# A change to a kernel

A Trainium2 kernel in raw Bass. Each change is traced through the code before it is run; then its result is given, and at the end why.

## The inputs

The reference program's inputs, by name, type and shape:

~~~text
x: float32 [8, 512, 1024]
cond_2048: float32 [8, 1024]
L0_cond_Wq: float32 [16, 512, 32]
L0_cond_Wk: float32 [16, 512, 32]
L0_cond_Wv: float32 [16, 512, 32]
L0_cond_Wo: float32 [512, 512]
L1_cond_coupling: float32 [1024, 1024]
L1_cond_bias: float32 [1024]
~~~

## The kernel

This version passes the check below.

~~~python
import concourse.bass as bass
from concourse import mybir
from contextlib import ExitStack
import struct
F32 = mybir.dt.float32
F16 = mybir.dt.float16
I32 = mybir.dt.int32
ALU = mybir.AluOpType
ACT = mybir.ActivationFunctionType
AX = mybir.AxisListType
P = 128
B = 8
T = 512
N = 1024
NC = N // P
KT = T // P
DK = 32
VROW = 2 * DK
COLS = NC * B
BANK = 512
NBANK = 8
HALVES = N // BANK
TILES = BANK // P
MASKED = -1e30
DT, EPS, ALPHA, BETA, CLAMP = 0.01, 0.08, 0.7, 0.8, 20.0
SHIFT = ALPHA / BETA
STAGES = 4
STEPS = T
RISE = DT / 2 * EPS
STEP = [DT / 2, DT / 2, DT, DT / 6]
THIRD = 5592405 / 2 ** 24
G1 = [1 - BETA * RISE, 1.0, 0.0]
G2 = [1 - BETA * RISE * G1[0], -BETA * RISE * G1[1], 1.0]
G3 = [1 - 2 * BETA * RISE * G2[0], -2 * BETA * RISE * G2[1], -2 * BETA * RISE * G2[2]]
P_SUM = [(k == 0) + 2 * G1[k] + 2 * G2[k] + G3[k] for k in range(3)]
Q_SUM = [-DT * RISE * G2[0], 1 - DT * RISE * G2[1], 2 - DT * RISE * G2[2]]
def single(x):
    return struct.unpack("f", struct.pack("f", x))[0]
CURVE = single(-STEP[3] / 3)
OFFSET = single((STEP[3] + THIRD) / CURVE)
Q_STEP = [single(THIRD * Q_SUM[1]), single(Q_SUM[2] / Q_SUM[1])]
Q_KEPT = 1 - THIRD - Q_STEP[0] - Q_STEP[0] * Q_STEP[1] - (CURVE * OFFSET - STEP[3] - THIRD)
P_ALL = 1 + P_SUM[1] + P_SUM[2]
Y_PART = single(1 + DT * RISE * G1[1])
CHUNKS = [(0, 3), (3, 8)]
NCH = len(CHUNKS)
ORDER = [(0, 0), (0, 1), (1, 0), (1, 1)]
PARTS = 2
FIRST, REST = range(PARTS)
SQ = 32
STRIPS = P // SQ
ROWS = PARTS * B
PE_STAGES = 2
UNROLLED = 2
TANH_EXP = 12
TANH_SCALE = 2.0 ** TANH_EXP
COUP_EXP = 14
UNIT_EXP = TANH_EXP + COUP_EXP
FORECASTS = [1.0, 1.5, 2.0]
DRIVE_LOADS = 8
MATRICES = 4
FILLED = MATRICES + 8
STORE_STEPS = 32
def build(nc, x, x_pt, cond, cond_p, wq, wk, wv, wo, coupling_t, bias_p, out_pt):
    ctx = ExitStack()
    with ctx:
        def sb(name, shape, dt=F32):
            return ctx.enter_context(nc.sbuf_tensor(name, shape, dt))
        def sem(name):
            return ctx.enter_context(nc.semaphore(name))
        drive = sb("drive", [P, T + 3, COLS])
        steps = drive[:, 1:1 + T, :]
        drive_cols = drive[:, :, :].rearrange("p t c -> p (t c)")
        coup = sb("coup", [P, NC, PARTS, STRIPS, NC, SQ], F16)
        tanh_parts = sb("tanh_parts", [P, 2, NC, ROWS], F16)
        xb = sb("xb", [P, KT, N])
        w_qkv = sb("w_qkv", [P, KT, 3 * DK])
        q_aug = sb("q_aug", [P, N])
        k_aug = sb("k_aug", [P, N])
        head_t = sb("head_t", [P, BANK])
        wo_sum = sb("wo_sum", [P, T])
        mask_v = sb("mask_v", [P, N])
        mask_bc = mask_v[0:DK + 1, :]
        v_t = mask_v[VROW:VROW + DK, :]
        v_sb = sb("v_sb", [P, NC, DK])
        stack_sum = v_sb[:, 0:STRIPS, :]
        probs = sb("probs", [P, 2, N])
        probs_t = sb("probs_t", [P, NC, BANK])
        neg_max = sb("neg_max", [P, NC])
        row_sum = sb("row_sum", [P, NC])
        inv_sum = sb("inv_sum", [P, NC])
        row_scale = sb("row_scale", [P, NC])
        ident = sb("ident", [P, P])
        stack = sb("stack", [P, P // DK, DK])
        ones_row = sb("ones_row", [1, P])
        col_max = sb("col_max", [P, NC])
        all_max = sb("all_max", [P, 1])
        top = sb("top", [1, 1])
        power = sb("power", [P, 1])
        inv_power = sb("inv_power", [P, 1])
        coup_scale = sb("coup_scale", [P, 1])
        cond_sb = sb("cond_sb", [P, NC, B])
        bias_sb = sb("bias_sb", [P, NC])
        xb_cols = xb[:, :, :].rearrange("p c n -> p (c n)")
        turned_sums = xb_cols[:, 0:NC * SQ].rearrange("p (c r) -> p c r", r=SQ)
        states = iter(range(NC * SQ, KT * N, COLS))
        def state():
            first = next(states)
            return xb_cols[:, first:first + COLS]
        units = state()
        unit = units[:, 0:len(FORECASTS)]
        inv_unit = units[:, 4:5]
        bounds = units[:, 8:12]
        q_st = [state() for s in range(STAGES)]
        q_raw = state()
        tanh_sb = state()
        square = state()
        square0 = state()
        cubic = state()
        base = state()
        z = state()
        z2 = state()
        z3 = state()
        z_first_part = state()
        forecast = state()
        drive_step = state()
        less_q = state()
        tanh_hat = state()
        p_st = state()
        p_raw = state()
        bias_b = state()
        drive_b = [state() for k in range(2)]
        drive_p = state()
        g0 = state()
        y = state()
        y_less = state()
        q_share = state()
        q_part = state()
        q_sum = [state() for k in range(3)]
        p_sum = [state() for k in range(4)]
        z_rest = state()
        ps = ctx.enter_context(nc.psum_tensor("ps", [P, NBANK, BANK], F32))
        score_ps = [ps[:, 0:2, :].rearrange("p a n -> p (a n)"), ps[:, 2:4, :].rearrange("p a n -> p (a n)")]
        turn_ps = [ps[:, 4, :], ps[:, 5, :]]
        head_ps = [ps[:, 6, :], ps[:, 2, :]]
        out_ps = [ps[:, 7, :], ps[:, 6, :]]
        wo_ps = ps[:, 6, :]
        qkv_ps = score_ps[0]
        small_ps = ps[:, 7, :]
        coup_loaded = [sem(f"coup_loaded{c}") for c in range(NC)]
        consts_loaded = sem("consts_loaded")
        wo_loaded = sem("wo_loaded")
        drive_loaded = sem("drive_loaded")
        x_loaded = sem("x_loaded")
        mask_loaded = sem("mask_loaded")
        stored = sem("stored")
        pool_ready = sem("pool_ready")
        stack_ready = sem("stack_ready")
        wo_summed = sem("wo_summed")
        wo_ready = sem("wo_ready")
        maxes_ready = sem("maxes_ready")
        max_turned = sem("max_turned")
        top_ready = sem("top_ready")
        max_spread = sem("max_spread")
        scale_ready = sem("scale_ready")
        unit_ready = sem("unit_ready")
        coup_high = sem("coup_high")
        coup_low = sem("coup_low")
        setup = sem("setup")
        qkv_done = sem("qkv_done")
        q_ready = sem("q_ready")
        k_ready = sem("k_ready")
        v_copied = sem("v_copied")
        mask_row_ready = sem("mask_row_ready")
        v_turned = sem("v_turned")
        v_ready = sem("v_ready")
        scores_done = sem("scores_done")
        max_ready = sem("max_ready")
        probs_ready = sem("probs_ready")
        turned = [sem("turned0"), sem("turned1")]
        turned_copied = [sem("turned_copied0"), sem("turned_copied1")]
        head_done = sem("head_done")
        head_ready = sem("head_ready")
        inv_ready = sem("inv_ready")
        row_scale_ready = sem("row_scale_ready")
        out_done = sem("out_done")
        out_added = sem("out_added")
        product_done = [sem(f"product_done{j}") for j in range(NCH)]
        product_turned = [sem(f"product_turned{j}") for j in range(NCH)]
        q_next = [sem(f"q_next{j}") for j in range(NCH)]
        tanh_ready = [sem(f"tanh_ready{j}") for j in range(NCH)]
        parts_ready = [sem(f"parts_ready{j}") for j in range(NCH)]
        start_ready = sem("start_ready")
        start_done = sem("start_done")
        start_hat = sem("start_hat")
        start_turned = sem("start_turned")
        forecast_ready = sem("forecast_ready")
        hat_ready = sem("hat_ready")
        square_ready = sem("square_ready")
        cubic_ready = sem("cubic_ready")
        q_share_ready = sem("q_share_ready")
        z_ready = sem("z_ready")
        q_part_ready = sem("q_part_ready")
        side_ready = sem("side_ready")
        traced = sem("traced")
        def cols(t, blocks):
            return t[:, B * blocks[0]:B * blocks[1]]
        def by_block(t, blocks):
            return cols(t, blocks).rearrange("p (c b) -> p c b", b=B)
        def product(stage, j):
            w = CHUNKS[j][1] - CHUNKS[j][0]
            return ps[:, NCH * (stage % 2) + j, 0:w * SQ]
        def turned_sum(j, part):
            return turned_sums[:, CHUNKS[j][0]:CHUNKS[j][1], B * part:B * (part + 1)]
        def first_sums():
            return turned_sums[:, :, B * FIRST:B * (FIRST + 1)]
        def all_blocks(t):
            return t.rearrange("p (c b) -> p c b", b=B)
        def tanh_part(parity, j, part):
            return tanh_parts[:, parity, CHUNKS[j][0]:CHUNKS[j][1], B * part:B * (part + 1)]
        def coup_stage(c):
            first = T - (NC - c) * N // COLS
            return steps[:, first:first + N // COLS, :].rearrange("p t c -> p (t c)")
        def coup_strip(c, g):
            return coup_stage(c).rearrange("p (c g i) -> p g c i", g=STRIPS, i=SQ)[:, g, :, :]
        def wait_if_any(engine, semaphore, count):
            if not (isinstance(count, int) and count == 0):
                engine.wait_ge(semaphore, count)
        block = ctx.enter_context(nc.Block())
        @block.sync
        def _(sp):
            for i, w in enumerate((wq, wk, wv)):
                sp.dma_start(w_qkv[:, :, DK * i:DK * (i + 1)],
                             w.rearrange("(c p) d -> p c d", p=P)).then_inc(consts_loaded, 16)
            sp.dma_start(cond_sb[:, :, :], cond_p).then_inc(consts_loaded, 16)
            sp.dma_start(bias_sb[:, :], bias_p).then_inc(consts_loaded, 16)
            def load(b):
                wait_if_any(sp, qkv_done, b)
                sp.dma_start(xb[:, :, :], x[bass.ds(b, 1), :, :].rearrange("o (c p) n -> p (o c) n", p=P))\
                  .then_inc(x_loaded, 16)
                wait_if_any(sp, k_ready, b)
                wait_if_any(sp, mask_row_ready, b)
                sp.dma_start(mask_bc[:, :], cond[bass.ds(b, 1), :].broadcast_to([DK + 1, N]))\
                  .then_inc(mask_loaded, 16)
            load(0)
            for c in range(NC):
                sp.dma_start(coup_stage(c), coupling_t[P * c:P * (c + 1), :]).then_inc(coup_loaded[c], 16)
            for i in range(DRIVE_LOADS):
                if i == DRIVE_LOADS - DRIVE_LOADS // 4:
                    sp.wait_ge(coup_high, NC)
                    sp.wait_ge(coup_low, NC)
                s = slice(i * T // DRIVE_LOADS, (i + 1) * T // DRIVE_LOADS)
                sp.dma_start(steps[:, s, :], x_pt[:, s, :]).then_inc(drive_loaded, 16)
            with sp.Fori(1, B) as b:
                load(b)
            with sp.Fori(0, T // STORE_STEPS) as i:
                sp.wait_ge(traced, i * STORE_STEPS + (1 + STORE_STEPS))
                sp.dma_start(out_pt[:, bass.ds(i * STORE_STEPS, STORE_STEPS), :],
                             steps[:, bass.ds(i * STORE_STEPS, STORE_STEPS), :]).then_inc(stored, 16)
            sp.wait_ge(stored, 16 * (T // STORE_STEPS))
        @block.gpsimd
        def _(pool):
            nc.gpsimd.memset(ident[:, :], 0.0).then_inc(pool_ready, 1)
            pool.wait_ge(pool_ready, 1)
            nc.gpsimd.memset(stack[:, :, :], 0.0).then_inc(pool_ready, 1)
            pool.wait_ge(pool_ready, 2)
            nc.gpsimd.affine_select(out=ident[:, :], in_=ident[:, :], compare_op=ALU.not_equal, fill=1.0,
                                    base=0, pattern=[[-1, P]], channel_multiplier=1).then_inc(pool_ready, 1)
            pool.wait_ge(pool_ready, 3)
            nc.gpsimd.affine_select(out=stack[:, :, :], in_=stack[:, :, :], compare_op=ALU.not_equal,
                                    fill=1.0, base=0, pattern=[[-DK, P // DK], [-1, DK]],
                                    channel_multiplier=1).then_inc(pool_ready, 1)
            fills = [(wo_sum[:, :], 0.0), (ones_row[:, :], 1.0), (head_t[:, :], 0.0),
                     (q_aug[:, :], 0.0), (k_aug[:, :], 0.0), (q_aug[DK:DK + 1, :], 1.0),
                     (drive[:, 0, :], 0.0), (drive[:, 1 + T:3 + T, :], 0.0)]
            for i, (buffer, value) in enumerate(fills):
                pool.wait_ge(pool_ready, 4 + i)
                nc.gpsimd.memset(buffer, value).then_inc(pool_ready, 1)
        @block.scalar
        def _(act):
            act.dma_start(probs[:, :, :].rearrange("p a (c n) -> p (a c) n", n=T),
                          wo.rearrange("(c p) n -> p c n", p=P)).then_inc(wo_loaded, 16)
            def copy_turned(b, t):
                act.wait_ge(turned[1], b * NC + (t + 1))
                q0 = P * (t % TILES)
                if t % TILES == 0:
                    wait_if_any(act, head_done, b * HALVES + t // TILES)
                nc.scalar.activation(probs_t[:, 4:8, q0:q0 + P],
                                     turn_ps[1].rearrange("p (k q) -> p k q", q=P), ACT.Copy)\
                  .then_inc(turned_copied[1], 1)
            def copy_q_v(b):
                act.wait_ge(qkv_done, b + 1)
                nc.scalar.activation(q_aug[0:DK, :], qkv_ps[0:DK, :], ACT.Copy).then_inc(q_ready, 1)
                nc.scalar.activation(v_t[:, :], qkv_ps[2 * DK:3 * DK, :], ACT.Copy).then_inc(v_copied, 1)
            def copy_head(b, half):
                act.wait_ge(head_done, b * HALVES + (half + 1))
                wait_if_any(act, out_done, b * NC + TILES * half)
                nc.scalar.activation(head_t[:, :], head_ps[half], ACT.Copy).then_inc(head_ready, 1)
            def attend(b, more):
                for t in range(NC):
                    act.wait_ge(max_ready, b * NC + (t + 1))
                    if t < 2:
                        wait_if_any(act, turned[1], b * NC)
                    else:
                        act.wait_ge(turned[1], b * NC + (t - 1))
                    nc.scalar.activation(probs[:, t % 2, :], score_ps[t % 2], ACT.Exp,
                                         bias=neg_max[:, t:t + 1],
                                         accum_out=row_sum[:, t:t + 1]).then_inc(probs_ready, 1)
                    if t == TILES + 1:
                        copy_head(b, 0)
                    if t >= 1:
                        copy_turned(b, t - 1)
                if more:
                    copy_q_v(b + 1)
                copy_turned(b, NC - 1)
                copy_head(b, 1)
            act.wait_ge(pool_ready, FILLED)
            copy_q_v(0)
            act.wait_ge(scale_ready, 1)
            for c in range(NC):
                for g in range(STRIPS):
                    last = nc.scalar.activation(coup[:, c, 0, g, :, :], coup_strip(c, g), ACT.Copy,
                                                scale=coup_scale[:, 0:1])
                last.then_inc(coup_high, 1)
            attend(0, True)
            with act.Fori(1, B - 1) as b:
                attend(b, True)
            attend(B - 1, False)
            def tanh(q, j, count):
                act.wait_ge(q_next[j], count)
                nc.scalar.activation(cols(tanh_sb, CHUNKS[j]), cols(q, CHUNKS[j]), ACT.Tanh, scale=unit_of[1.0])\
                  .then_inc(tanh_ready[j], 1)
            def first_part_as_now(parity, j, count):
                act.wait_ge(tanh_ready[j], count)
                nc.scalar.activation(tanh_part(parity, j, FIRST), by_block(tanh_sb, CHUNKS[j]), ACT.Copy,
                                     scale=TANH_SCALE).then_inc(parts_ready[j], 1)
            def forecast_tanh(factor, forecasts, made):
                act.wait_ge(parts_ready[NCH - 1], act.snap(made * PARTS))
                act.wait_ge(forecast_ready, forecasts)
                nc.scalar.activation(tanh_hat[:, :], forecast[:, :], ACT.Tanh, scale=unit_of[factor])\
                  .then_inc(hat_ready, 1)
            def first_part_from_forecast(parity, forecasts, made):
                act.wait_ge(hat_ready, forecasts)
                act.wait_ge(parts_ready[NCH - 1], act.snap(made * PARTS))
                for j in range(NCH):
                    nc.scalar.activation(tanh_part(parity, j, FIRST), by_block(tanh_hat, CHUNKS[j]), ACT.Copy,
                                         scale=TANH_SCALE).then_inc(parts_ready[j], 1)
            unit_of = {}
            act.wait_ge(unit_ready, 1)
            for i, factor in enumerate(FORECASTS):
                unit_of[factor] = act.alloc_register(f"unit{i}")
                act.load(unit_of[factor], unit[0:1, i:i + 1].bitcast(I32))
            for j in range(NCH):
                tanh(q_st[0], j, 1)
            for j in range(NCH):
                act.wait_ge(tanh_ready[j], 1)
                nc.scalar.activation(tanh_part(1, j, FIRST), by_block(tanh_sb, CHUNKS[j]), ACT.Copy,
                                     scale=TANH_SCALE).then_inc(start_ready, 1)
            for j in range(NCH):
                first_part_as_now(0, j, 1)
            nc.scalar.activation(square[:, :], q_st[0][:, :], ACT.Square, scale=unit_of[1.0]).then_inc(square_ready, 1)
            nc.scalar.activation(tanh_hat[:, :], q_st[0][:, :], ACT.Tanh, scale=unit_of[1.0]).then_inc(start_hat, 1)
            act.wait_ge(start_hat, 1)
            act.wait_ge(start_done, 1)
            act.wait_ge(parts_ready[NCH - 1], PARTS)
            for j in range(NCH):
                nc.scalar.activation(tanh_part(1, j, FIRST), by_block(tanh_hat, CHUNKS[j]), ACT.Copy,
                                     scale=TANH_SCALE).then_inc(parts_ready[j], 1)
            with act.Fori(1, 1 + STAGES * STEPS, STAGES * UNROLLED) as now:
                for u in range(STAGES * UNROLLED):
                    s = u % STAGES
                    following = (s + 1) % STAGES
                    parity = following % 2
                    made = act.snap(now + 1)
                    q = q_st[following] if following else q_raw
                    for j in range(NCH):
                        tanh(q, j, made)
                    if following == 0:
                        act.wait_ge(side_ready, now)
                    nc.scalar.activation(square[:, :], q_st[following][:, :], ACT.Square, scale=unit_of[1.0]).then_inc(square_ready, 1)
                    if following % 2 == 1:
                        forecast_tanh(2.0 if following == 1 else 1.5, act.snap(made >> 1), made)
                    first_part_from_forecast(1 - parity, act.snap(made >> 1), made)
                    if s == 0:
                        nc.scalar.activation(q_share[:, :], q_st[0][:, :], ACT.Copy, scale=Q_KEPT)\
                          .then_inc(q_share_ready, STAGES)
                        nc.scalar.activation(q_part[:, :], q_st[1][:, :], ACT.Copy, scale=1 - Y_PART)\
                          .then_inc(q_part_ready, STAGES)
                    now = made
        @block.tensor
        def _(pe):
            pe.wait_ge(stack_ready, 1)
            pe.wait_ge(wo_loaded, 16)
            wo_rows = probs[:, :, :].rearrange("p a (c n) -> p (a c) n", n=T)
            for c in range(KT):
                last = nc.tensor.matmul(wo_ps, stack_sum[:, :, :].rearrange("p g d -> p (g d)"), wo_rows[:, c, :],
                                        start=(c == 0), stop=(c == KT - 1))
            last.then_inc(wo_summed, 1)
            def scores(b, t):
                if t == 1:
                    wait_if_any(pe, probs_ready, b * NC)
                    wait_if_any(pe, head_ready, b * HALVES)
                if t >= 2:
                    pe.wait_ge(probs_ready, b * NC + (t - 1))
                for h in range(HALVES):
                    last = nc.tensor.matmul(score_ps[t % 2][:, BANK * h:BANK * (h + 1)],
                                            q_aug[:, P * t:P * (t + 1)], k_aug[:, BANK * h:BANK * (h + 1)],
                                            start=True, stop=True)
                last.then_inc(scores_done, 1)
            def turn(b, t):
                pe.wait_ge(probs_ready, b * NC + (t + 1))
                for h in range(2):
                    if t == 0 and h == 0:
                        pe.wait_ge(v_ready, b + 1)
                    elif t == 0:
                        wait_if_any(pe, turned_copied[h], b * NC)
                    else:
                        pe.wait_ge(turned_copied[h], b * NC + t)
                    for k in range(4):
                        kb = 4 * h + k
                        last = nc.tensor.transpose(turn_ps[h][:, P * k:P * (k + 1)],
                                                   probs[:, t % 2, P * kb:P * (kb + 1)], ident[:, :])
                    last.then_inc(turned[h], 1)
            def head(b, half):
                for h in range(2):
                    pe.wait_ge(turned_copied[h], b * NC + TILES * (half + 1))
                if half == 0:
                    wait_if_any(pe, out_added, b * NC)
                for k in range(NC):
                    g = k % STRIPS
                    last = nc.tensor.matmul(head_ps[half][DK * g:DK * (g + 1), :], v_sb[:, k, :], probs_t[:, k, :],
                                            start=(k < STRIPS), stop=(k >= NC - STRIPS),
                                            tile_position=(0, DK * g), skip_group_check=True)
                last.then_inc(head_done, 1)
            def output(done, t):
                pe.wait_ge(head_ready, done * HALVES + (t // TILES + 1))
                if t >= 2:
                    pe.wait_ge(out_added, done * NC + (t - 1))
                q0 = P * (t % TILES)
                nc.tensor.matmul(out_ps[t % 2], head_t[:, q0:q0 + P], wo_sum[:, :], start=True, stop=True)\
                  .then_inc(out_done, 1)
            def project(b):
                pe.wait_ge(x_loaded, b * 16 + 16)
                if not isinstance(b, int) or b > 0:
                    pe.wait_ge(probs_ready, b * NC - 1)
                for h in range(HALVES):
                    for c in range(KT):
                        last = nc.tensor.matmul(qkv_ps[0:3 * DK, BANK * h:BANK * (h + 1)], w_qkv[:, c, :],
                                                xb[:, c, BANK * h:BANK * (h + 1)],
                                                start=(c == 0), stop=(c == KT - 1))
                last.then_inc(qkv_done, 1)
            def attend(b, more):
                pe.wait_ge(v_copied, b + 1)
                wait_if_any(pe, turned_copied[0], b * NC)
                pe.wait_ge(q_ready, b + 1)
                pe.wait_ge(k_ready, b + 1)
                pe.wait_ge(mask_row_ready, b + 1)
                scores(b, 0)
                for c in range(NC):
                    last = nc.tensor.transpose(turn_ps[0][:, DK * c:DK * (c + 1)],
                                               v_t[:, P * c:P * (c + 1)],
                                               ident[VROW:VROW + DK, VROW:VROW + DK])
                last.then_inc(v_turned, 1)
                for t in range(1, NC):
                    scores(b, t)
                    if t == TILES + 1:
                        head(b, 0)
                    turn(b, t - 1)
                    if t <= TILES and not (isinstance(b, int) and b == 0):
                        output(b - 1, TILES + t - 1)
                    if t > TILES + 1:
                        output(b, t - TILES - 2)
                if more:
                    project(b + 1)
                turn(b, NC - 1)
                for t in range(2, TILES):
                    output(b, t)
                head(b, 1)
            pe.wait_ge(consts_loaded, 16 * 5)
            project(0)
            pe.wait_ge(maxes_ready, 2)
            pe.wait_ge(pool_ready, FILLED)
            nc.tensor.transpose(small_ps[0:1, 0:P], all_max[:, :], ident[:, :]).then_inc(max_turned, 1)
            pe.wait_ge(top_ready, 1)
            nc.tensor.matmul(small_ps[:, 0:1], ones_row[:, :], top[:, :], start=True, stop=True)\
              .then_inc(max_spread, 1)
            pe.wait_ge(wo_ready, 1)
            attend(0, True)
            with pe.Fori(1, B - 1) as b:
                attend(b, True)
            attend(B - 1, False)
            for t in range(TILES, NC):
                output(B - 1, t)
            def products(s, kj, j, begins, ends):
                n0, n1 = CHUNKS[j]
                for k in range(*CHUNKS[kj]):
                    for part in range(PARTS):
                        for g in range(STRIPS):
                            last = nc.tensor.matmul(
                                product(s, j)[SQ * g:SQ * g + ROWS, :],
                                tanh_parts[:, s % 2, k, :],
                                coup[:, k, part, g, n0:n1, :].rearrange("p c i -> p (c i)"),
                                start=begins and k == CHUNKS[kj][0] and part == 0,
                                stop=ends and k == CHUNKS[kj][1] - 1 and part == PARTS - 1,
                                tile_position=(0, SQ * g), skip_group_check=True)
                return last
            pe.wait_ge(start_ready, NCH + 1)
            for kj, j in ORDER:
                last = products(1, kj, j, kj == 0, kj == NCH - 1)
            last.then_inc(start_done, 1)
            with pe.Fori(PARTS, PARTS * (1 + STAGES * STEPS), PARTS * PE_STAGES) as parts:
                for s in range(PE_STAGES):
                    seen = [False] * NCH
                    left = [NCH] * NCH
                    for place, (kj, j) in enumerate(ORDER):
                        if not seen[kj]:
                            pe.wait_ge(parts_ready[kj], parts)
                            seen[kj] = True
                        left[j] -= 1
                        last = products(s, kj, j, left[j] == NCH - 1, left[j] == 0)
                        if left[j] == 0:
                            last.then_inc(product_done[j], 1)
                        if place == len(ORDER) // 2:
                            after = pe.snap(parts + PARTS)
                    parts = after
        @block.vector
        def _(dve):
            V = nc.vector
            def axpy(out, a, factor, c, op1=ALU.add):
                return V.scalar_tensor_tensor(out=out, in0=a, scalar=factor, in1=c, op0=ALU.mult, op1=op1)
            dve.wait_ge(pool_ready, MATRICES)
            for g in range(STRIPS):
                last = V.tensor_reduce(stack_sum[:, g, :], stack[:, :, :].rearrange("p i d -> p d i"), AX.X, ALU.add)
            last.then_inc(stack_ready, 1)
            dve.wait_ge(wo_summed, 1)
            dve.wait_ge(pool_ready, MATRICES + 1)
            V.tensor_copy(wo_sum[:, :], wo_ps).then_inc(wo_ready, 1)
            def row_max(b, t):
                dve.wait_ge(scores_done, b * NC + (t + 1))
                V.tensor_reduce(neg_max[:, t:t + 1], score_ps[t % 2], AX.X, ALU.max, negate=True)\
                 .then_inc(max_ready, 1)
            def copy_turned_low(b, t):
                dve.wait_ge(turned[0], b * NC + (t + 1))
                q0 = P * (t % TILES)
                if t % TILES == 0:
                    wait_if_any(dve, head_done, b * HALVES + t // TILES)
                V.tensor_copy(probs_t[:, 0:4, q0:q0 + P], turn_ps[0].rearrange("p (k q) -> p k q", q=P))\
                 .then_inc(turned_copied[0], 1)
            def scale_rows(b, half):
                r = slice(TILES * half, TILES * (half + 1))
                dve.wait_ge(probs_ready, b * NC + TILES * (half + 1))
                V.reciprocal(inv_sum[:, r], row_sum[:, r]).then_inc(inv_ready, 1)
                dve.wait_ge(inv_ready, b * HALVES + (half + 1))
                V.tensor_tensor(row_scale[:, r].rearrange("p (c o) -> p c o", o=1),
                                inv_sum[:, r].rearrange("p (c o) -> p c o", o=1),
                                cond_sb[:, r, bass.ds(b, 1)], ALU.mult).then_inc(row_scale_ready, 1)
            def add_output(done, t):
                dve.wait_ge(out_done, done * NC + (t + 1))
                dve.wait_ge(row_scale_ready, done * HALVES + (t // TILES + 1))
                column = steps[:, :, bass.ds(done + B * t, 1)].rearrange("p t o -> p (t o)")
                axpy(column, out_ps[t % 2], row_scale[:, t:t + 1], column).then_inc(out_added, 1)
            dve.wait_ge(consts_loaded, 16 * 5)
            dve.wait_ge(pool_ready, FILLED)
            def scale_k(b):
                dve.wait_ge(qkv_done, b + 1)
                dve.wait_ge(mask_loaded, b * 16 + 16)
                axpy(k_aug[0:DK, :], qkv_ps[DK:2 * DK, :], DK ** -0.5, mask_bc[0:DK, :], ALU.mult)\
                    .then_inc(k_ready, 1)
                V.tensor_scalar(k_aug[DK:DK + 1, :], mask_bc[DK:DK + 1, :], -MASKED, MASKED, ALU.mult, ALU.add)\
                 .then_inc(mask_row_ready, 1)
            def attend(b, more):
                dve.wait_ge(v_turned, b + 1)
                V.tensor_copy(v_sb[:, :, :].rearrange("p c d -> p (c d)"), turn_ps[0][:, 0:NC * DK])\
                 .then_inc(v_ready, 1)
                for t in range(NC):
                    row_max(b, t)
                    if t >= 1:
                        copy_turned_low(b, t - 1)
                    if 1 <= t <= TILES and not (isinstance(b, int) and b == 0):
                        add_output(b - 1, TILES + t - 1)
                    if t == TILES + 1:
                        scale_rows(b, 0)
                    if t > TILES + 1:
                        if isinstance(b, int) and b == 0:
                            dve.wait_ge(drive_loaded, 16 * DRIVE_LOADS)
                        add_output(b, t - TILES - 2)
                if more:
                    scale_k(b + 1)
                copy_turned_low(b, NC - 1)
                for t in range(2, TILES):
                    add_output(b, t)
                scale_rows(b, 1)
            for c in range(NC):
                dve.wait_ge(coup_loaded[c], 16)
                last = V.tensor_reduce(col_max[:, c:c + 1], coup_stage(c), AX.X, ALU.max,
                                       apply_absolute_value=True)
            last.then_inc(maxes_ready, 1)
            dve.wait_ge(maxes_ready, 1)
            V.tensor_reduce(all_max[:, :], col_max[:, :], AX.X, ALU.max).then_inc(maxes_ready, 1)
            scale_k(0)
            dve.wait_ge(max_turned, 1)
            V.tensor_reduce(top[:, :], small_ps[0:1, 0:P], AX.X, ALU.max).then_inc(top_ready, 1)
            dve.wait_ge(max_spread, 1)
            V.tensor_scalar(all_max[:, :], small_ps[:, 0:1], 2.0 ** -64, 2.0 ** 100, ALU.max, ALU.min)\
             .then_inc(setup, 1)
            dve.wait_ge(setup, 1)
            V.tensor_scalar(power[:, :].bitcast(I32), all_max[:, :].bitcast(I32), 0x7f800000, None,
                            ALU.bitwise_and).then_inc(setup, 1)
            dve.wait_ge(setup, 2)
            V.reciprocal(inv_power[:, :], power[:, :]).then_inc(setup, 1)
            dve.wait_ge(setup, 3)
            V.tensor_scalar(coup_scale[:, :], inv_power[:, :], 2.0 ** COUP_EXP, None, ALU.mult)\
             .then_inc(scale_ready, 1)
            dve.wait_ge(scale_ready, 1)
            for c in range(NC):
                dve.wait_ge(coup_high, c + 1)
                for g in range(STRIPS):
                    last = V.scalar_tensor_tensor(out=coup[:, c, 1, g, :, :], in0=coup_strip(c, g),
                                                  scalar=coup_scale[:, 0:1], in1=coup[:, c, 0, g, :, :],
                                                  op0=ALU.mult, op1=ALU.subtract)
                last.then_inc(coup_low, 1)
            attend(0, True)
            with dve.Fori(1, B - 1) as b:
                attend(b, True)
            attend(B - 1, False)
            for t in range(TILES, NC):
                add_output(B - 1, t)
            for i, factor in enumerate(FORECASTS):
                last = V.tensor_scalar(unit[:, i:i + 1], power[:, :], factor * 2.0 ** -UNIT_EXP, None, ALU.mult)
            last.then_inc(unit_ready, 1)
            last = V.tensor_scalar(inv_unit[:, :], inv_power[:, :], 2.0 ** UNIT_EXP, None, ALU.mult)
            for i, bound in enumerate([-CLAMP, CLAMP, -CLAMP - SHIFT, CLAMP - SHIFT]):
                last = V.tensor_scalar(bounds[:, i:i + 1], inv_power[:, :], 2.0 ** UNIT_EXP, single(bound),
                                       ALU.mult, ALU.mult)
            last.then_inc(setup, 1)
            V.memset(ps[:, 0:2 * NCH, :].rearrange("p a n -> p (a n)"), 0.0)
            V.memset(tanh_parts[:, 1, :, B * REST:B * (REST + 1)], 0.0).then_inc(start_ready, 1)
            dve.wait_ge(setup, 4)
            V.tensor_scalar(q_st[0][:, :], cond_sb[:, :, :].rearrange("p c b -> p (c b)"), inv_unit[:, 0:1], None,
                            ALU.mult)
            V.tensor_scalar(p_st[:, :], cond_sb[:, :, :].rearrange("p c b -> p (c b)"), -SHIFT, inv_unit[:, 0:1],
                            ALU.add, ALU.mult)
            V.memset(z[:, :], 0.0).then_inc(setup, 1)
            dve.wait_ge(setup, 5)
            for c in range(NC):
                last = V.tensor_scalar(cols(y, (c, c + 1)), cols(z, (c, c + 1)), bias_sb[:, c:c + 1],
                                       -SHIFT, ALU.add, ALU.add)
            last.then_inc(setup, 1)
            dve.wait_ge(setup, 6)
            for j in range(NCH):
                V.engine_nop().then_inc(q_next[j], 1)
            V.tensor_scalar(bias_b[:, :], y[:, :], inv_unit[:, 0:1], None, ALU.mult).then_inc(setup, 1)
            dve.wait_ge(setup, 7)
            axpy(drive_b[1][:, :], steps[:, 1, :], inv_unit[:, 0:1], bias_b[:, :])
            axpy(drive_b[0][:, :], steps[:, 0, :], inv_unit[:, 0:1], bias_b[:, :]).then_inc(setup, 1)
            dve.wait_ge(setup, 8)
            V.tensor_tensor(drive_p[:, :], drive_b[0][:, :], p_st[:, :], ALU.subtract).then_inc(setup, 1)
            def turn_product(s, j, now):
                dve.wait_ge(product_done[j], now)
                V.transpose(turned_sums[:, CHUNKS[j][0]:CHUNKS[j][1], :].rearrange("p c r -> p (c r)"),
                            product(s, j)).then_inc(product_turned[j], 1)
            def q_of(s, j, now):
                dve.wait_ge(product_turned[j], now)
                out = q_st[s + 1] if s + 1 < STAGES else q_raw
                axpy(by_block(out, CHUNKS[j]), turned_sum(j, REST), STEP[s],
                     by_block(base, CHUNKS[j])).then_inc(q_next[j], 1)
            def rest_of(parity, j, made):
                dve.wait_ge(tanh_ready[j], made)
                axpy(tanh_part(parity, j, REST), by_block(tanh_sb, CHUNKS[j]), TANH_SCALE,
                     tanh_part(1 - parity, j, FIRST), ALU.subtract).then_inc(parts_ready[j], 1)
            def cubic_of(stage, made):
                dve.wait_ge(square_ready, made)
                V.scalar_tensor_tensor(out=cubic[:, :], in0=square[:, :], scalar=-3.0 if stage < 3 else OFFSET,
                                       in1=q_st[stage][:, :], op0=ALU.add, op1=ALU.mult)\
                 .then_inc(cubic_ready, 1)
            def base_of(stage, made):
                dve.wait_ge(cubic_ready, made)
                axpy(base[:, :], cubic[:, :], -STEP[stage] / 3 if stage < 3 else CURVE, z_first_part[:, :])
            def with_first_part(stage, out, z_of_stage, made):
                dve.wait_ge(z_ready, made)
                return axpy(all_blocks(out), first_sums(), STEP[stage], all_blocks(z_of_stage))
            def z_of_first():
                return axpy(z[:, :], drive_p[:, :], DT / 2, q_st[0][:, :]).then_inc(z_ready, 1)
            def z_of_second():
                axpy(z2[:, :], g0[:, :], -DT / 2 * RISE, z[:, :]).then_inc(z_ready, 1)
            def y_of():
                axpy(y[:, :], drive_p[:, :], DT / Y_PART, q_st[0][:, :]).then_inc(side_ready, 1)
            def y_less_g0():
                axpy(y_less[:, :], g0[:, :], -DT * RISE * G1[0] / Y_PART, y[:, :])
            def z_of_third(now):
                dve.wait_ge(q_part_ready, now)
                axpy(z3[:, :], y_less[:, :], Y_PART, q_part[:, :]).then_inc(z_ready, 1)
            def q_sum_g0():
                axpy(q_sum[0][:, :], g0[:, :], Q_SUM[0] / (DT / 2), drive_p[:, :])
            def q_sum_r1():
                axpy(q_sum[1][:, :], q_sum[0][:, :], DT / 2 / Q_SUM[1], q_st[1][:, :]).then_inc(side_ready, 1)
            def q_sum_r2(now):
                dve.wait_ge(side_ready, now)
                axpy(q_sum[2][:, :], q_st[2][:, :], Q_STEP[1], q_sum[1][:, :])
            def z_without_last(now):
                dve.wait_ge(q_share_ready, now)
                axpy(z_rest[:, :], q_sum[2][:, :], Q_STEP[0], q_share[:, :]).then_inc(z_ready, 1)
            def forecast_third(made):
                dve.wait_ge(q_next[NCH - 1], made)
                axpy(forecast[:, :], q_st[0][:, :], -0.5, q_st[1][:, :]).then_inc(forecast_ready, 1)
            def drive_step_of(now_at):
                V.tensor_tensor(drive_step[:, :], drive_b[1 - now_at][:, :], drive_b[now_at][:, :], ALU.subtract)
            def less_q_of():
                axpy(less_q[:, :], drive_step[:, :], DT, q_st[0][:, :], ALU.subtract)
            def forecast_first(made):
                dve.wait_ge(q_next[NCH - 1], made)
                axpy(forecast[:, :], less_q[:, :], 1 / 3, q_st[3][:, :]).then_inc(forecast_ready, 1)
            def g0_of():
                axpy(g0[:, :], p_st[:, :], -BETA, q_st[0][:, :])
            def p_sum_g0():
                axpy(p_sum[0][:, :], g0[:, :], P_SUM[0] / P_ALL, q_st[0][:, :], ALU.subtract)
            def p_sum_r1():
                axpy(p_sum[1][:, :], q_st[1][:, :], P_SUM[1] / P_ALL, p_sum[0][:, :])
            def p_sum_q2():
                axpy(p_sum[2][:, :], q_st[2][:, :], P_SUM[2] / P_ALL, p_sum[1][:, :])
            def p_sum_q3(made):
                dve.wait_ge(q_next[NCH - 1], made)
                axpy(p_sum[3][:, :], q_st[3][:, :], 1 / P_ALL, p_sum[2][:, :]).then_inc(side_ready, 1)
            def p_next(now):
                dve.wait_ge(side_ready, now)
                axpy(p_raw[:, :], p_sum[3][:, :], DT / 6 * EPS * P_ALL, p_st[:, :])
            def clip_p():
                V.tensor_scalar(p_st[:, :], p_raw[:, :], bounds[:, 2:3], bounds[:, 3:4], ALU.max, ALU.min)
            def look_ahead(into, at):
                axpy(drive_b[into][:, :], drive_cols[:, bass.ds(at, COLS)], inv_unit[:, 0:1], bias_b[:, :])
            def drive_less_p(now_at):
                V.tensor_tensor(drive_p[:, :], drive_b[now_at][:, :], p_st[:, :], ALU.subtract)
            def clip_q(made):
                dve.wait_ge(q_next[NCH - 1], made)
                V.tensor_scalar(q_st[0][:, :], q_raw[:, :], bounds[:, 0:1], bounds[:, 1:2], ALU.max, ALU.min)\
                 .then_inc(side_ready, 1)
            def trace(at):
                at = drive_cols[:, bass.ds(at, COLS)]
                axpy(at, q_st[0][:, :], unit[:, 0:1], at).then_inc(traced, 1)
            dve.wait_ge(setup, 9)
            z_of_first()
            for j in range(NCH):
                dve.wait_ge(start_ready, NCH + 1)
                rest_of(0, j, 1)
            cubic_of(0, 1)
            dve.wait_ge(start_done, 1)
            for j in range(NCH):
                last = V.transpose(turned_sums[:, CHUNKS[j][0]:CHUNKS[j][1], :].rearrange("p c r -> p (c r)"),
                                   product(1, j))
            last.then_inc(start_turned, 1)
            dve.wait_ge(start_turned, 1)
            with_first_part(0, z_first_part, z, 1).then_inc(setup, 1)
            dve.wait_ge(setup, 10)
            base_of(0, 1)
            axpy(g0[:, :], p_st[:, :], -BETA, q_st[0][:, :]).then_inc(setup, 1)
            dve.wait_ge(setup, 11)
            drive_step_of(0)
            def until_rest(s, now_at, now):
                following = (s + 1) % STAGES
                parity = following % 2
                made = after(now)
                turn_product(s, 0, now)
                if s == 0:
                    y_of()
                if s == 1:
                    trace((now - 2) * (COLS // STAGES))
                if s == 2:
                    p_sum_q2()
                if s == 3:
                    look_ahead(now_at, (now + 2 * STAGES) * (COLS // STAGES))
                q_of(s, 0, now)
                if s == 0:
                    z_of_second()
                if s == 1:
                    z_of_third(now)
                if s == 2:
                    z_without_last(now)
                if s == 3:
                    clip_p()
                turn_product(s, 1, now)
                rest_of(parity, 0, made)
                q_of(s, 1, now)
                if s == 0:
                    y_less_g0()
                    q_sum_g0()
                if s == 1:
                    q_sum_r1()
                if s == 2:
                    p_sum_q3(made)
                if s == 3:
                    drive_less_p(1 - now_at)
                    clip_q(made)
                rest_of(parity, 1, made)
                if s == 0:
                    forecast_third(made)
                    with_first_part(1, z_first_part, z2, made)
                return made
            def after_rest(s, now_at, made):
                if s == 0:
                    cubic_of(1, made)
                    p_sum_g0()
                    base_of(1, made)
                if s == 1:
                    with_first_part(2, z_first_part, z3, made)
                    p_sum_r1()
                    cubic_of(2, made)
                    q_sum_r2(made - 1)
                    base_of(2, made)
                    less_q_of()
                if s == 2:
                    forecast_first(made)
                    with_first_part(3, z_first_part, z_rest, made)
                    cubic_of(3, made)
                    p_next(made - 1)
                    base_of(3, made)
                if s == 3:
                    dve.wait_ge(side_ready, made - 1)
                    z_of_first()
                    g0_of()
                    with_first_part(0, z_first_part, z, made)
                    cubic_of(0, made)
                    drive_step_of(1 - now_at)
                    base_of(0, made)
            def after(now):
                return now + 1 if isinstance(now, int) else dve.snap(now + 1)
            def stage(s, now_at, now):
                made = until_rest(s, now_at, now)
                after_rest(s, now_at, made)
                return made
            between = [((u + 1) % STAGES, (u + 1) // STAGES % 2) for u in range(STAGES * UNROLLED - 1)]
            made = until_rest(0, 0, 1)
            with dve.Fori(2, 2 + STAGES * (STEPS - UNROLLED), STAGES * UNROLLED) as now:
                after_rest(0, 0, now)
                for s, now_at in between:
                    now = stage(s, now_at, now)
                until_rest(0, 0, now)
            now = 2 + STAGES * (STEPS - UNROLLED)
            after_rest(0, 0, now)
            for s, now_at in between:
                now = stage(s, now_at, now)
            trace(STEPS * COLS)
def kernel(x, cond_2048, L0_cond_Wq, L0_cond_Wk, L0_cond_Wv, L0_cond_Wo, L1_cond_coupling, L1_cond_bias):
    import numpy as np
    import concourse.bacc as bacc
    from concourse.bass_utils import run_bass_kernel_spmd
    x, cond, coupling, bias = (np.asarray(a) for a in (x, cond_2048, L1_cond_coupling, L1_cond_bias))
    arrays = {
        "x": x,
        "x_pt": x.reshape(B, T, NC, P).transpose(3, 1, 2, 0).reshape(P, T, COLS),
        "cond": cond,
        "cond_p": cond.reshape(B, NC, P).transpose(2, 1, 0),
        "wq": np.asarray(L0_cond_Wq)[1],
        "wk": np.asarray(L0_cond_Wk)[1],
        "wv": np.asarray(L0_cond_Wv)[1],
        "wo": np.asarray(L0_cond_Wo),
        "coupling_t": coupling.T,
        "bias_p": bias.reshape(NC, P).T,
    }
    arrays = {k: np.ascontiguousarray(a) for k, a in arrays.items()}
    nc = bacc.Bacc("TRN2", target_bir_lowering=False, num_devices=1,
                   dynamic_dma_scratch_size=1024)
    args = [nc.dram_tensor(f"in_{k}", a.shape, mybir.dt.from_np(a.dtype), kind="ExternalInput").ap()
            for k, a in arrays.items()]
    out = nc.dram_tensor("out_pt", (P, T, COLS), F32, kind="ExternalOutput").ap()
    build(nc, *args, out)
    r = run_bass_kernel_spmd(nc, [{f"in_{k}": a for k, a in arrays.items()}], core_ids=[0])
    got = np.asarray(r.results[0]["out_pt"])
    return np.ascontiguousarray(got.reshape(P, T, NC, B).transpose(3, 1, 2, 0).reshape(B, T, N))
~~~

## The check

Each version is built for the chip and then run in the instruction-level simulator with its race detector on. The run must end, and the outputs must be finite and agree with the reference within bounds. A version can fail by a data race, a semaphore race, a deadlock, NaN or inf, wrong values, a read of memory that it has not written, or a refusal by the build. The simulator fills memory that was never written with NaN and refuses most reads of bytes that still belong to an earlier tile.

## Change 1, to the kernel above

~~~diff
--- before.py
+++ after.py
@@ -622,9 +622,6 @@
             attend(0, True)
             with dve.Fori(1, B - 1) as b:
                 attend(b, True)
-            attend(B - 1, False)
-            for t in range(TILES, NC):
-                add_output(B - 1, t)
             for i, factor in enumerate(FORECASTS):
                 last = V.tensor_scalar(unit[:, i:i + 1], power[:, :], factor * 2.0 ** -UNIT_EXP, None, ALU.mult)
             last.then_inc(unit_ready, 1)
@@ -633,8 +630,7 @@
                 last = V.tensor_scalar(bounds[:, i:i + 1], inv_power[:, :], 2.0 ** UNIT_EXP, single(bound),
                                        ALU.mult, ALU.mult)
             last.then_inc(setup, 1)
-            V.memset(ps[:, 0:2 * NCH, :].rearrange("p a n -> p (a n)"), 0.0)
-            V.memset(tanh_parts[:, 1, :, B * REST:B * (REST + 1)], 0.0).then_inc(start_ready, 1)
+            V.memset(tanh_parts[:, 1, :, B * REST:B * (REST + 1)], 0.0)
             dve.wait_ge(setup, 4)
             V.tensor_scalar(q_st[0][:, :], cond_sb[:, :, :].rearrange("p c b -> p (c b)"), inv_unit[:, 0:1], None,
                             ALU.mult)
@@ -650,7 +646,15 @@
             for j in range(NCH):
                 V.engine_nop().then_inc(q_next[j], 1)
             V.tensor_scalar(bias_b[:, :], y[:, :], inv_unit[:, 0:1], None, ALU.mult).then_inc(setup, 1)
+            attend(B - 1, False)
+            V.memset(ps[:, 0:2, :].rearrange("p a n -> p (a n)"), 0.0)
+            V.memset(ps[:, 3, :], 0.0)
+            add_output(B - 1, TILES)
+            V.memset(head_ps[1], 0.0).then_inc(start_ready, 1)
+            for t in range(TILES + 1, NC):
+                add_output(B - 1, t)
             dve.wait_ge(setup, 7)
+            dve.wait_ge(out_added, B * NC)
             axpy(drive_b[1][:, :], steps[:, 1, :], inv_unit[:, 0:1], bias_b[:, :])
             axpy(drive_b[0][:, :], steps[:, 0, :], inv_unit[:, 0:1], bias_b[:, :]).then_inc(setup, 1)
             dve.wait_ge(setup, 8)
~~~

### Trace

1. The hunks, in order.
- Hunk 1 removes `attend(B - 1, False)` and the four tail `add_output` calls from their place ahead of the unit set-up on the vector queue.
- Hunk 2 drops the one memset of PSUM banks 0-3 and takes `start_ready` off the `tanh_parts` memset.
- Hunk 3 puts `attend(7, False)` after the `bias_b` write. Then come memsets of banks 0-1 and bank 3, `add_output(7, 4)`, a memset of `head_ps[1]` (bank 2) carrying `start_ready`, `add_output(7, 5..7)`, and a new `dve.wait_ge(out_added, B * NC)`.

2. Set-up now runs before batch 7's attention and writes `units`, `q_st[0]`, `p_st`, `z`, `y`, `bias_b`. All are columns of `xb` at 256 and up. Is `xb` still being read? Its last load is `load(7)`, and its last reader is `project(7)`, which PE runs inside `attend(6, True)`. The vector loop's last trip, b=6, runs `scale_k(7)`, which has `dve.wait_ge(qkv_done, b + 1)` = 8. `qkv_done` rises once per project, on its last matmul, and PE matmuls complete in program order. So 8 means `xb` was loaded and fully read, and the early writes are safe.

3. Does attention for batch 7 use any of those bytes? It touches `probs`, `probs_t`, `v_sb`, `head_t`, `row_scale`, `cond_sb` and `steps`, none in `xb`. The set-up only reads `cond_sb`, `bias_sb` and `power`, all already written.

4. `setup` values: 3 after `inv_power`, 4 after bounds, 5 after `z`, 6 after `y`, 7 after `bias_b`. The waits on 4, 5 and 6 sit between those writes as before. None depends on another engine, so the move cannot block the vector queue.

5. ScalarE may see `unit_ready` and `q_next[j]` = 1 earlier. Its queue reaches those waits only after its own `attend(B - 1, False)`. It then writes `tanh_sb`, `square`, `tanh_hat` and the FIRST parts while the vector queue may still be adding outputs. Those outputs read banks 6 and 7 and write `steps`, which ScalarE does not touch here. The REST memset covers rows 8-15 of parity 1, while ScalarE writes rows 0-7.

6. Are banks 0, 1 and 3 idle when cleared? They are `score_ps[0]` and the upper half of `score_ps[1]`. `attend(7, False)` ends with `scale_rows(7, 1)`, whose `dve.wait_ge(probs_ready, b * NC + TILES * (half + 1))` is 56+8=64. That is the eighth Exp of batch 7, so ScalarE has read both score buffers, and the scores preceded it. No `project` follows batch 7, so banks 0-1 are not rewritten. `head(7, 1)` may be running then, but in bank 2. The PSUM page makes collisions a matter of bank and quadrant, so a bank 3 memset beside it is clear.

7. Is bank 2 free at `V.memset(head_ps[1], 0.0)`? PE writes it in `head(7, 1)` and ScalarE reads it in `copy_head(7, 1)`. `add_output(7, 4)` comes first and waits `out_done` >= 61. PE's `output(7, 4)` waits `head_ready` >= 7*2+2 = 16, which that copy posts. The chain from copy to `head_ready` to `out_done` to the memset covers both the write and the read.

8. Could PE be stuck behind this order? `output(7, 7)` needs `out_added` >= 62, posted by `add_output(7, 5)`. `output(7, 5)` and `output(7, 6)` need 60 and 61, from tiles 3 and 4. The memsets before `add_output(7, 4)` need nothing from PE beyond step 6, so no cycle forms.

9. `start_ready` still totals 3: two from ScalarE, one from the bank 2 memset. PE waits `NCH + 1` = 3 before `products(1)`, which write banks 2 and 3. The earlier bank 0, 1, 3 and REST memsets precede that increment on the same strict FIFO vector queue. The REST memset also lies well before many waited instructions. All four banks are initialized, so the transposes' unused strip rows are not unwritten.

10. `drive_b` reads `steps` columns that `add_output` updates. The increments total 8 per batch, 64 in all, and the new wait asks 64, so every output is in place, the last four included. `setup` then reaches 8, 9, 10 and 11 as its waits expect.

11. No fault is found. No operand form is new: vector fp32 memsets into PSUM. The riskiest new access is the bank 2 memset, closed by `pe.wait_ge(head_ready, done * HALVES + (t // TILES + 1))` behind `add_output(7, 4)`. The forecast is that the version passes.

Verdict before the run: it passes the check (chance of passing: 93 in 100).

### Result

The version passed the check.

## Why change 1 passed

A near version failed with a data race:

~~~text
RaceCondition: Single-core race (core 0)
READ(drive) without proper synchronization with prior op WRITE(drive) which is DVE instruction #324, but this READ is only synchronized with DVE instructions through #323.
[cut]
~~~

From that version to this one:

~~~diff
--- before.py
+++ after.py
@@ -655,4 +655,5 @@
                 add_output(B - 1, t)
             dve.wait_ge(setup, 7)
+            dve.wait_ge(out_added, B * NC)
             axpy(drive_b[1][:, :], steps[:, 1, :], inv_unit[:, 0:1], bias_b[:, :])
             axpy(drive_b[0][:, :], steps[:, 0, :], inv_unit[:, 0:1], bias_b[:, :]).then_inc(setup, 1)
~~~

The easiest place to break was `axpy(drive_b[1][:, :], steps[:, 1, :], ...)`, which reads the columns that batch 7's `add_output` calls update in `steps`. In the kernel before the change, those updates came ahead of the increments that take `setup` to 4 through 7, so `dve.wait_ge(setup, 7)` also covered them. The change puts `attend(B - 1, False)` and the tail outputs after the `bias_b` write that makes `setup` 7. That wait is now met by an older instruction and says nothing about the late writes.

The near version lacks only `dve.wait_ge(out_added, B * NC)`. Its message has a READ of `drive` that is synchronized through #323 but not with the WRITE #324. The last `add_output` waits for `output(7, 7)`, which itself waited for `out_added` 62, tile 5's update. So #323 is likely tile 5 and #324 tile 6, with tile 7 equally uncovered.

Each batch adds 8 to `out_added`, so 64 is reached only after the last update. The deciding rule is on the Trainium skill's VectorE page: same-engine order does not make a read after a write safe, and a semaphore does. The message agrees.

The trace in hindsight. The forecast was right. Step 10 decided it: 8 increments in each of 8 batches give 64, and the new wait asks for 64, so all eight tiles of batch 7 are in `steps` before `drive_b` is formed. It did not spell out that `setup` 7 had stopped covering those writes, which the near version's race shows. No step's conclusion is false here, though step 3 leaves `inv_power`, also already written, off its list of what the set-up reads. The pass settles, for the simulator, the bank clearing order of steps 6 and 7 and the early writes into `xb` of step 2. Behaviour on a chip was not run.

To carry over. When writes move past the increment that a later same-engine reader waits on, check that the wait still covers them. If it does not, the reader needs a wait or an explicit drain that does cover them, such as a wait on the moved writes' own semaphore at its full count.
